# Main adjacency product moved from three split-precision matmuls per bank to one plain fp32 matmul reading the loaded tile ring, with the ring's reload gating and the item-weight buffer adapted

A Trainium2 kernel in raw Bass, reviewed for correctness before it was run.

## The reference

~~~python
import numpy as np
import jax
import jax.numpy as jnp
def _softmax(x, axis=-1):
    return jax.nn.softmax(x, axis=axis)
def _gelu(x):
    return jax.nn.gelu(x, approximate=True)
def _silu(x):
    return jax.nn.silu(x)
def _sigmoid(x):
    return jax.nn.sigmoid(x)
def _layernorm(x, axis=-1, eps=1e-05):
    m = jnp.mean(x, axis=axis, keepdims=True)
    v = jnp.var(x, axis=axis, keepdims=True)
    return (x - m) / jnp.sqrt(v + eps)
def _scatter_add(tgt, idx, src, axis=0):
    return tgt.at[idx].add(src)
def _segment_sum(src, seg, n):
    return jax.ops.segment_sum(src, seg, n)
kernel_name = 'mk_adj_preln_d1_adj_r2_491e4d'
def setup_inputs(seed: int=0):
    np.random.seed(seed)
    _w = jnp.asarray
    def _rec_inputs():
        import jax
        import jax.numpy as jnp
        _gk = jax.random.key(seed)
        x = -8.776e-05 + 1 * jax.random.normal(jax.random.fold_in(_gk, 1), (10000, 128), jnp.float32)
        _w = (1.0 + jnp.arange(10000, dtype=jnp.float32)) ** (-0.5)
        _w = _w / _w.mean()
        _pij = jnp.clip(0.0016 * _w[:, None] * _w[None, :], 0.0, 1.0)
        _a = jax.random.uniform(jax.random.fold_in(_gk, 2), (10000, 10000)) < _pij
        _a = jnp.logical_or(_a, jnp.eye(10000, dtype=bool))
        _af = _a.astype(jnp.float32)
        _af = _af * jax.random.uniform(jax.random.fold_in(_gk, 3), (10000, 10000), jnp.float32, 0.05, 1)
        adj = _af
        return (x, adj)
    x, adj = _rec_inputs()
    def _L0_gnn_setup():
        import jax, jax.numpy as jnp
        import numpy as np
        N_USER = 10000
        N_ITEM = 10000
        HID = 128
        key = jax.random.key(seed)
        k1, k2, k3, k4, k5, k6, k7 = jax.random.split(key, 7)
        scale = 1.0 / np.sqrt(HID)
        return {'user_feat': jax.random.normal(k1, (N_USER, HID), dtype=jnp.float32), 'item_feat': jax.random.normal(k2, (N_ITEM, HID), dtype=jnp.float32), 'adj': jax.random.uniform(k3, (N_USER, N_ITEM), dtype=jnp.float32), 'W_item': jax.random.uniform(k4, (HID, HID), dtype=jnp.float32, minval=-scale, maxval=scale), 'b_item': jax.random.uniform(k5, (HID,), dtype=jnp.float32, minval=-scale, maxval=scale), 'W_user': jax.random.uniform(k6, (HID, HID), dtype=jnp.float32, minval=-scale, maxval=scale), 'b_user': jax.random.uniform(k7, (HID,), dtype=jnp.float32, minval=-scale, maxval=scale)}
    _L0_gnn_all = _L0_gnn_setup()
    _L0_gnn_in = {k: v for k, v in _L0_gnn_all.items() if k in ('item_feat', 'W_item', 'b_item', 'W_user', 'b_user')}
    del _L0_gnn_all
    return {'x': x, 'adj': adj, 'L0_gnn_item_feat': _L0_gnn_in['item_feat'], 'L0_gnn_W_item': _L0_gnn_in['W_item'], 'L0_gnn_b_item': _L0_gnn_in['b_item'], 'L0_gnn_W_user': _L0_gnn_in['W_user'], 'L0_gnn_b_user': _L0_gnn_in['b_user']}
def reference(x, adj, L0_gnn_item_feat, L0_gnn_W_item, L0_gnn_b_item, L0_gnn_W_user, L0_gnn_b_user):
    import jax
    import jax.numpy as jnp
    def _L0_gnn_ref(user_feat, item_feat, adj, W_item, b_item, W_user, b_user):
        import jax, jax.numpy as jnp
        import numpy as np
        N_USER = 10000
        N_ITEM = 10000
        HID = 128
        h = item_feat @ W_item.T + b_item
        b = user_feat @ W_user.T + b_user
        return jax.nn.relu(adj @ h + b)
    h = jnp.maximum(_layernorm(x, axis=-1), 0.0)
    x = x + _L0_gnn_ref(h, L0_gnn_item_feat, adj, L0_gnn_W_item, L0_gnn_b_item, L0_gnn_W_user, L0_gnn_b_user)
    return x
_drawn_inputs = setup_inputs
def setup_inputs(seed=0):
    import zlib
    import numpy as np
    out = dict(_drawn_inputs(seed))
    spreads = {}
    factors = {}
    for name, (base, spread) in spreads.items():
        noise = np.random.default_rng([zlib.crc32(name.encode()), seed]).standard_normal(out[name].shape)
        drawn = base * np.exp(spread * noise) if base else spread * noise
        out[name] = jnp.asarray(drawn.astype(out[name].dtype))
    for name, factor in factors.items():
        out[name] = (out[name] * factor).astype(out[name].dtype)
    return out
~~~

## The kernel before

This version passed the check below.

~~~python
from contextlib import ExitStack
import concourse.bass as bass
from concourse import mybir
P = 128
HID = 128
N_USER = 10000
N_ITEM = 10000
BANK = 500
BANKS = 4
BLOCK = BANK * BANKS
BLOCKS = N_USER // BLOCK
CHUNKS = BLOCKS * BANKS
TILES = N_ITEM // P
TAIL = N_ITEM - TILES * P
STACK = 4 * TAIL
A_SLOTS = 6
PART_SLOTS = 3
XG = 4
HC = 3
H_CHUNKS = TILES // HC
ITEM_COLS = TILES * P + STACK
SECTION = 3 * A_SLOTS
EPS = 1e-5
F32 = mybir.dt.float32
F32R = mybir.dt.float32r
ALU = mybir.AluOpType
ACT = mybir.ActivationFunctionType
assert BLOCKS * BLOCK == N_USER and TILES % A_SLOTS == 0 and TILES % PART_SLOTS == 0
assert TILES == A_SLOTS + BANKS * SECTION and H_CHUNKS % 2 == 0
assert A_SLOTS * BLOCK >= ITEM_COLS and STACK == P // 2
def build(nc, adj_main, adj_tail, x_rows, x_cols, item_cols, w_item_t, w_user_t, b_item_rows, b_user_rows,
          identity, split_masks, out):
    ctx = ExitStack()
    with ctx:
        def sb(name, shape, dt=F32):
            return ctx.enter_context(nc.sbuf_tensor(name, shape, dt))
        def sem(name):
            return ctx.enter_context(nc.semaphore(name))
        a_ring = sb("a_ring", [P, A_SLOTS * BLOCK])
        high_ring = sb("high_ring", [P, PART_SLOTS * BLOCK], F32R)
        low_ring = sb("low_ring", [P, PART_SLOTS * BLOCK], F32R)
        h_high = sb("h_high", [P, TILES * HID], F32R)
        h_low = sb("h_low", [P, TILES * HID], F32R)
        h_sum = sb("h_sum", [P, 2, HC * HID])
        tail_h = sb("tail_h", [P, HID])
        tail_weights = sb("tail_weights", [P, HID], F32R)
        tail_raw = sb("tail_raw", [P, 2, BANK])
        tail_moving = sb("tail_moving", [P, 2, BANK], F32R)
        xr = sb("xr", [P, 2, XG * HID])
        user_t = sb("user_t", [P, 2, XG * P])
        xo = sb("xo", [P, BLOCK])
        w_item = sb("w_item", [P, HID])
        w_user = sb("w_user", [P, HID])
        b_item = sb("b_item", [P, HID])
        ident = sb("ident", [P, P])
        masks = sb("masks", [P, 2])
        eps = sb("eps", [P, 1])
        stats = sb("stats", [P, XG, 6])
        mean_var = sb("mean_var", [P, XG, 2])
        std = sb("std", [P, XG])
        rstd = sb("rstd", [P, XG])
        sums = [ctx.enter_context(nc.psum_tensor(f"sums{b}", [P, 512], F32)) for b in range(BANKS)]
        xt_ps = [ctx.enter_context(nc.psum_tensor(f"xt_ps{e}", [P, 512], F32)) for e in range(2)]
        h_ps = [ctx.enter_context(nc.psum_tensor(f"h_ps{e}", [P, 512], F32)) for e in range(2)]
        consts_in = sem("consts_in")
        item_in = [sem(f"item_in{s}") for s in range(A_SLOTS)]
        a_in = [sem(f"a_in{s}") for s in range(A_SLOTS)]
        xr_in = [sem(f"xr_in{e}") for e in range(2)]
        tail_in = [sem(f"tail_in{e}") for e in range(2)]
        x_cols_in = sem("x_cols_in")
        out_stored = sem("out_stored")
        h_multiplied = sem("h_multiplied")
        h_summed = sem("h_summed")
        h_high_done = sem("h_high_done")
        h_low_done = sem("h_low_done")
        ready = sem("ready")
        high_done = sem("high_done")
        low_done = sem("low_done")
        tile_used = sem("tile_used")
        bank_done = sem("bank_done")
        bank_free = [sem(f"bank_free{b}") for b in range(BANKS)]
        stats_done = sem("stats_done")
        moments_done = sem("moments_done")
        std_done = sem("std_done")
        rstd_done = sem("rstd_done")
        x_normal = sem("x_normal")
        xt_done = [sem(f"xt_done{e}") for e in range(2)]
        user_done = sem("user_done")
        tail_high_done = sem("tail_high_done")
        tail_done = [sem(f"tail_done{e}") for e in range(2)]
        tail_used = [sem(f"tail_used{e}") for e in range(2)]
        CONSTS = 6
        block = ctx.enter_context(nc.Block())
        def a_slot(s):
            return a_ring[:, s * BLOCK:(s + 1) * BLOCK]
        def part(ring, s):
            return ring[:, s * BLOCK:(s + 1) * BLOCK]
        def item_slot_cols(s):
            return min(BLOCK, ITEM_COLS - s * BLOCK)
        @block.sync
        def _(sp):
            sp.dma_start(w_item[:, :], w_item_t).then_inc(consts_in, 16)
            sp.dma_start(b_item[:, :], b_item_rows).then_inc(consts_in, 16)
            for s in range(A_SLOTS):
                n = item_slot_cols(s)
                sp.dma_start(a_ring[:, s * BLOCK:s * BLOCK + n],
                             item_cols[:, s * BLOCK:s * BLOCK + n]).then_inc(item_in[s], 16)
            sp.dma_start(w_user[:, :], w_user_t).then_inc(consts_in, 16)
            sp.dma_start(ident[:, :], identity).then_inc(consts_in, 16)
            sp.dma_start(masks[:, :], split_masks).then_inc(consts_in, 16)
            sp.dma_start(tail_h[STACK:P, :], b_user_rows).then_inc(consts_in, 16)
            def load_tile(tile, s):
                sp.dma_start(a_slot(s), adj_main[bass.ds(tile * P, P), :]).then_inc(a_in[s], 16)
            def load_tiles(tile, groups):
                with sp.Fori(0, groups) as k:
                    for s in range(A_SLOTS):
                        sp.wait_ge(low_done, tile + k * A_SLOTS + (s - A_SLOTS + 1))
                        load_tile(tile + k * A_SLOTS + s, s)
            def load_block(n):
                first = TILES * n
                if isinstance(n, int):
                    for s in range(A_SLOTS):
                        last_tile = min(TILES, ((s + 1) * BLOCK - 1) // P)
                        sp.wait_ge(h_multiplied, last_tile // HC + 1)
                        load_tile(s, s)
                else:
                    load_tiles(first, 1)
                for q in range(BANKS):
                    e, use = q % 2, 2 * n + q // 2
                    reused = not isinstance(n, int) or use > 0
                    if reused:
                        sp.wait_ge(xt_done[e], use)
                    sp.dma_start(xr[:, e, :], x_rows[bass.ds((n * BANKS + q) * P, P), :]).then_inc(xr_in[e], 16)
                    if reused:
                        sp.wait_ge(tail_done[e], use)
                    sp.dma_start(tail_raw[0:STACK, e, :],
                                 adj_tail[bass.ds((n * BANKS + q) * STACK, STACK), :]).then_inc(tail_in[e], 16)
                    if q == 1 and not isinstance(n, int):
                        sp.wait_ge(bank_free[BANKS - 1], n)
                        sp.dma_start(out[bass.ds((n - 1) * P, P), :], xo[:, :]).then_inc(out_stored, 16)
                    if q == 2:
                        if not isinstance(n, int):
                            sp.wait_ge(out_stored, n * 16)
                        sp.dma_start(xo[:, :], x_cols[bass.ds(n * P, P), :]).then_inc(x_cols_in, 16)
                    load_tiles(first + A_SLOTS + q * SECTION, SECTION // A_SLOTS)
            load_block(0)
            with sp.Fori(1, BLOCKS) as n:
                load_block(n)
            for b in range(BANKS):
                sp.wait_ge(bank_free[b], BLOCKS)
                sp.dma_start(out[(BLOCKS - 1) * P:BLOCKS * P, b * BANK:(b + 1) * BANK],
                             xo[:, b * BANK:(b + 1) * BANK]).then_inc(out_stored, 16)
            sp.wait_ge(out_stored, (BLOCKS - 1 + BANKS) * 16)
        @block.scalar
        def _(act):
            def h_high_part(c, e):
                act.wait_ge(h_summed, c + 1)
                nc.scalar.activation(h_high[:, bass.ts(c, HC * HID)], h_sum[:, e, :],
                                     ACT.Copy).then_inc(h_high_done, 1)
            with act.Fori(0, H_CHUNKS // 2) as i:
                for e in range(2):
                    h_high_part(2 * i + e, e)
            act.wait_ge(consts_in, CONSTS * 16)
            act.wait_ge(h_summed, H_CHUNKS + 1)
            nc.scalar.activation(tail_weights[:, :], tail_h[:, :], ACT.Copy).then_inc(h_high_done, 1)
            def high_tile(loads, used, s, r):
                act.wait_ge(a_in[s], loads * 16)
                if used is not None:
                    act.wait_ge(tile_used, used)
                nc.scalar.activation(part(high_ring, r), a_slot(s), ACT.Copy).then_inc(high_done, 1)
            def high_sections(n, half, reused):
                for e in range(2):
                    use = 2 * n + half
                    chunk = BANKS * n + 2 * half + e
                    tiles = TILES * n + 2 * SECTION * half + (A_SLOTS + e * SECTION)
                    group = (TILES // A_SLOTS) * n + 6 * half + (1 + e * 3)
                    def some(j0):
                        for j in range(j0, j0 + A_SLOTS):
                            high_tile(group + (j // A_SLOTS + 1), tiles + (j - PART_SLOTS + 1),
                                      j % A_SLOTS, j % PART_SLOTS)
                    act.wait_ge(tail_in[e], (use + 1) * 16)
                    if reused:
                        act.wait_ge(tail_used[e], use)
                    nc.scalar.activation(tail_moving[0:STACK, e, :], tail_raw[0:STACK, e, :],
                                         ACT.Copy).then_inc(tail_high_done, 1)
                    some(0)
                    act.wait_ge(moments_done, chunk + 1)
                    nc.scalar.activation(std[:, :], mean_var[:, :, 1], ACT.Sqrt,
                                         bias=eps[:, 0:1]).then_inc(std_done, 1)
                    some(A_SLOTS)
                    act.wait_ge(xt_done[e], use + 1)
                    nc.scalar.activation(user_t[:, e, :], xt_ps[e][:, :], ACT.Relu).then_inc(user_done, 1)
                    some(2 * A_SLOTS)
            def high_block(n, first=False):
                for j in range(A_SLOTS):
                    used = None if first and j < PART_SLOTS else n * TILES + (j - PART_SLOTS + 1)
                    high_tile(n * (TILES // A_SLOTS) + 1, used, j, j % PART_SLOTS)
                if first:
                    for half in range(BANKS // 2):
                        high_sections(n, half, half > 0)
                else:
                    with act.Fori(0, BANKS // 2) as half:
                        high_sections(n, half, True)
            act.wait_ge(ready, 1)
            high_block(0, first=True)
            with act.Fori(1, BLOCKS) as n:
                high_block(n)
        @block.vector
        def _(dve):
            dve.wait_ge(consts_in, CONSTS * 16)
            nc.vector.memset(eps[:, :], EPS)
            nc.vector.memset(tail_moving[STACK:P, :, :].bitcast(F32), 1.0).then_inc(ready, 1)
            b_wide = b_item[:, :].unsqueeze(1).to_broadcast([P, HC, HID])
            def add_bias(c, e, first=False):
                if not first:
                    dve.wait_ge(h_low_done, c - 1)
                dve.wait_ge(h_multiplied, c + 1)
                nc.vector.tensor_tensor(h_sum[:, e, :].rearrange("p (t h) -> p t h", t=HC),
                                        h_ps[e][:, 0:HC * HID].rearrange("p (t h) -> p t h", t=HC),
                                        b_wide, ALU.add).then_inc(h_summed, 1)
            def h_low_part(c, e):
                dve.wait_ge(h_high_done, c + 1)
                nc.vector.tensor_tensor(h_low[:, bass.ts(c, HC * HID)], h_sum[:, e, :],
                                        h_high[:, bass.ts(c, HC * HID)].bitcast(F32),
                                        ALU.subtract).then_inc(h_low_done, 1)
            add_bias(0, 0, first=True)
            add_bias(1, 1, first=True)
            with dve.Fori(0, H_CHUNKS // 2 - 1) as i:
                for e in range(2):
                    h_low_part(2 * i + e, e)
                    add_bias(2 * i + (e + 2), e)
            h_low_part(H_CHUNKS - 2, 0)
            dve.wait_ge(h_multiplied, H_CHUNKS + 1)
            nc.vector.tensor_tensor(tail_h[0:STACK, :], h_ps[0][0:STACK, 0:HID], b_item[0:STACK, :],
                                    ALU.add).then_inc(h_summed, 1)
            h_low_part(H_CHUNKS - 1, 1)
            dve.wait_ge(h_high_done, H_CHUNKS + 1)
            nc.vector.scalar_tensor_tensor(out=tail_weights[:, :], in0=tail_weights[:, :].bitcast(F32),
                                           scalar=masks[:, 1:2], in1=tail_h[:, :], op0=ALU.mult,
                                           op1=ALU.add).then_inc(ready, 1)
            def low_tile(done, s, r):
                dve.wait_ge(high_done, done)
                nc.vector.tensor_tensor(part(low_ring, r), a_slot(s), part(high_ring, r).bitcast(F32),
                                        ALU.subtract).then_inc(low_done, 1)
            def finish_bank(n, b):
                if b < BANKS - 1:
                    dve.wait_ge(bank_done, n * (BANKS - 1) + (b - BANKS + 2))
                else:
                    dve.wait_ge(tile_used, n * TILES)
                dve.wait_ge(x_cols_in, n * 16)
                nc.vector.scalar_tensor_tensor(out=xo[:, b * BANK:(b + 1) * BANK], in0=sums[b][:, 0:BANK],
                                               scalar=0.0, in1=xo[:, b * BANK:(b + 1) * BANK], op0=ALU.max,
                                               op1=ALU.add).then_inc(bank_free[b], 1)
            def low_block(n, first=False):
                for j in range(A_SLOTS):
                    low_tile(n * TILES + (j + 1), j, j % PART_SLOTS)
                    if j == 1 and not first:
                        for b in range(BANKS):
                            finish_bank(n, b)
                with dve.Fori(0, BANKS // 2) as half:
                    for e in range(2):
                        use = 2 * n + half
                        chunk = BANKS * n + 2 * half + e
                        tiles = TILES * n + 2 * SECTION * half + (A_SLOTS + e * SECTION)
                        def some(start, end):
                            for j in range(start, end):
                                low_tile(tiles + (j + 1), j % A_SLOTS, j % PART_SLOTS)
                        dve.wait_ge(xr_in[e], (use + 1) * 16)
                        for g in range(XG):
                            last = nc.vector.bn_stats(stats[:, g, :], xr[:, e, g * HID:(g + 1) * HID])
                        last.then_inc(stats_done, 1)
                        dve.wait_ge(stats_done, chunk + 1)
                        some(0, 1)
                        for g in range(XG):
                            last = nc.vector.bn_aggr(mean_var[:, g, :], stats[:, g, :])
                        last.then_inc(moments_done, 1)
                        some(1, A_SLOTS)
                        dve.wait_ge(std_done, chunk + 1)
                        nc.vector.reciprocal(rstd[:, :], std[:, :]).then_inc(rstd_done, 1)
                        dve.wait_ge(rstd_done, chunk + 1)
                        for g in range(XG):
                            rows = xr[:, e, g * HID:(g + 1) * HID]
                            last = nc.vector.tensor_scalar(rows, rows, mean_var[:, g, 0:1], rstd[:, g:g + 1],
                                                           ALU.subtract, ALU.mult)
                        last.then_inc(x_normal, 1)
                        dve.wait_ge(tail_high_done, chunk + 1)
                        nc.vector.scalar_tensor_tensor(out=tail_moving[0:STACK, e, :],
                                                       in0=tail_moving[0:STACK, e, :].bitcast(F32),
                                                       scalar=masks[0:STACK, 0:1], in1=tail_raw[0:STACK, e, :],
                                                       op0=ALU.mult, op1=ALU.add).then_inc(tail_done[e], 1)
                        some(A_SLOTS, 2 * A_SLOTS)
                        some(2 * A_SLOTS, SECTION)
            low_block(0, first=True)
            with dve.Fori(1, BLOCKS) as n:
                low_block(n)
            for b in range(BANKS):
                finish_bank(BLOCKS, b)
        @block.tensor
        def _(pe):
            pe.wait_ge(consts_in, CONSTS * 16)
            for c in range(H_CHUNKS + 1):
                if c >= 2:
                    pe.wait_ge(h_summed, c - 1)
                for k in range(HC if c < H_CHUNKS else 1):
                    t = c * HC + k
                    m = P if t < TILES else STACK
                    for s in range(A_SLOTS):
                        if t * P <= s * BLOCK < t * P + m or (t == 0 and s == 0):
                            pe.wait_ge(item_in[s], 16)
                    last = nc.tensor.matmul(h_ps[c % 2][0:m, k * HID:(k + 1) * HID],
                                            a_ring[:, t * P:t * P + m], w_item[:, :], start=True, stop=True)
                last.then_inc(h_multiplied, 1)
            pe.wait_ge(h_low_done, H_CHUNKS)
            pe.wait_ge(ready, 2)
            def product(t, weights, ring, b, start=False, stop=False):
                r = t % PART_SLOTS
                return nc.tensor.matmul(sums[b][:, 0:BANK], weights[:, t * HID:(t + 1) * HID],
                                        ring[:, r * BLOCK + b * BANK:r * BLOCK + (b + 1) * BANK],
                                        start=start, stop=stop)
            def multiply_block(n, first=False):
                for t in range(TILES):
                    section, at = divmod(t - A_SLOTS, SECTION)
                    q, e = section, section % 2
                    if section >= 0 and at == A_SLOTS:
                        pe.wait_ge(x_normal, n * BANKS + (q + 1))
                        for g in range(XG):
                            last = nc.tensor.transpose(xt_ps[e][:, g * P:(g + 1) * P],
                                                       xr[:, e, g * HID:(g + 1) * HID], ident[:, :])
                        last.then_inc(xt_done[e], 1)
                    if section >= 0 and at == 2 * A_SLOTS + PART_SLOTS:
                        pe.wait_ge(user_done, n * BANKS + (q + 1))
                        nc.tensor.matmul(sums[q][:, 0:BANK], w_user[:, :], user_t[:, e, 0:BANK],
                                         start=False, stop=False)
                        pe.wait_ge(tail_done[e], n * 2 + (q // 2 + 1))
                        nc.tensor.matmul(sums[q][:, 0:BANK], tail_weights[:, :], tail_moving[:, e, :],
                                         start=False, stop=False).then_inc(tail_used[e], 1)
                    pe.wait_ge(low_done, n * TILES + (t + 1))
                    if t < TILES - 1:
                        for b in range(BANKS):
                            if t == 0 and not first:
                                pe.wait_ge(bank_free[b], n)
                            product(t, h_high, high_ring, b, start=(t == 0))
                        for b in range(BANKS):
                            product(t, h_high, low_ring, b)
                        for b in range(BANKS):
                            last = product(t, h_low, high_ring, b)
                        last.then_inc(tile_used, 1)
                    else:
                        for b in range(BANKS):
                            product(t, h_high, high_ring, b)
                            product(t, h_high, low_ring, b)
                            last = product(t, h_low, high_ring, b, stop=True)
                            last.then_inc(bank_done if b < BANKS - 1 else tile_used, 1)
            multiply_block(0, first=True)
            with pe.Fori(1, BLOCKS) as n:
                multiply_block(n)
def kernel(x, adj, L0_gnn_item_feat, L0_gnn_W_item, L0_gnn_b_item, L0_gnn_W_user, L0_gnn_b_user):
    import numpy as np
    import concourse.bacc as bacc
    from concourse.bass_utils import run_bass_kernel_spmd
    f = np.float32
    x, adj, item, wi, bi, wu, bu = (np.asarray(a) for a in (
        x, adj, L0_gnn_item_feat, L0_gnn_W_item, L0_gnn_b_item, L0_gnn_W_user, L0_gnn_b_user))
    whole = TILES * P
    adj_t = adj.T
    adj_main = np.empty((BLOCKS, TILES, P, BLOCK), f)
    for n in range(BLOCKS):
        adj_main[n] = adj_t[:whole, n * BLOCK:(n + 1) * BLOCK].reshape(TILES, P, BLOCK)
    adj_tail = np.tile(adj_t[whole:].reshape(TAIL, CHUNKS, BANK).transpose(1, 0, 2), (1, 4, 1))
    rows = np.zeros((CHUNKS, XG * P, HID), f)
    rows[:, :BANK] = x.reshape(CHUNKS, BANK, HID)
    bias_rows = np.zeros((P - STACK, HID), f)
    bias_rows[0:2] = bu
    masks = np.zeros((P, 2), f)
    masks[TAIL:2 * TAIL, 0] = masks[3 * TAIL:4 * TAIL, 0] = -1
    masks[2 * TAIL:4 * TAIL, 1] = masks[STACK + 1, 1] = -1
    arrays = {
        "adj_main": adj_main.reshape(BLOCKS * TILES * P, BLOCK),
        "adj_tail": adj_tail.reshape(CHUNKS * STACK, BANK),
        "x_rows": rows.reshape(CHUNKS, XG, P, HID).transpose(0, 2, 1, 3).reshape(CHUNKS * P, XG * HID),
        "x_cols": x.T.reshape(HID, BLOCKS, BLOCK).transpose(1, 0, 2).reshape(BLOCKS * HID, BLOCK),
        "item_cols": np.concatenate([item.T[:, :whole]] + [item.T[:, whole:]] * 4, axis=1),
        "w_item_t": wi.T, "w_user_t": wu.T,
        "b_item_rows": np.tile(bi, (P, 1)), "b_user_rows": bias_rows,
        "identity": np.eye(P, dtype=f), "split_masks": masks,
    }
    arrays = {k: np.ascontiguousarray(v) for k, v in arrays.items()}
    nc = bacc.Bacc("TRN2", target_bir_lowering=False, num_devices=1)
    args = [nc.dram_tensor(k, v.shape, mybir.dt.from_np(v.dtype), kind="ExternalInput").ap()
            for k, v in arrays.items()]
    out = nc.dram_tensor("out", (BLOCKS * HID, BLOCK), F32, kind="ExternalOutput").ap()
    build(nc, *args, out)
    r = run_bass_kernel_spmd(nc, [arrays], core_ids=[0])
    return np.ascontiguousarray(
        r.results[0]["out"].reshape(BLOCKS, HID, BLOCK).transpose(0, 2, 1).reshape(N_USER, HID))
~~~

## The change

The adjacency product no longer sums high×high, high×low and low×high in F32R. It issues one fp32 matmul per tile and bank, with the full item projection kept in `h_low` and the adjacency tile read straight from `a_ring`. Because the tensor engine now reads `a_ring`, the loader waits for `tile_used` instead of `low_done` before it refills a slot. The surrounding pipeline (splits, layernorm, user projection, tail and output) keeps its schedule.

~~~diff
--- before.py
+++ after.py
@@ -39,9 +39,9 @@
         a_ring = sb("a_ring", [P, A_SLOTS * BLOCK])
         high_ring = sb("high_ring", [P, PART_SLOTS * BLOCK], F32R)
         low_ring = sb("low_ring", [P, PART_SLOTS * BLOCK], F32R)
         h_high = sb("h_high", [P, TILES * HID], F32R)
-        h_low = sb("h_low", [P, TILES * HID], F32R)
+        h_low = sb("h_low", [P, TILES * HID], F32)
         h_sum = sb("h_sum", [P, 2, HC * HID])
         tail_h = sb("tail_h", [P, HID])
         tail_weights = sb("tail_weights", [P, HID], F32R)
         tail_raw = sb("tail_raw", [P, 2, BANK])
@@ -113,9 +113,9 @@
                 sp.dma_start(a_slot(s), adj_main[bass.ds(tile * P, P), :]).then_inc(a_in[s], 16)
             def load_tiles(tile, groups):
                 with sp.Fori(0, groups) as k:
                     for s in range(A_SLOTS):
-                        sp.wait_ge(low_done, tile + k * A_SLOTS + (s - A_SLOTS + 1))
+                        sp.wait_ge(tile_used, tile + k * A_SLOTS + (s - A_SLOTS + 1))
                         load_tile(tile + k * A_SLOTS + s, s)
             def load_block(n):
                 first = TILES * n
                 if isinstance(n, int):
@@ -219,11 +219,9 @@
                                         h_ps[e][:, 0:HC * HID].rearrange("p (t h) -> p t h", t=HC),
                                         b_wide, ALU.add).then_inc(h_summed, 1)
             def h_low_part(c, e):
                 dve.wait_ge(h_high_done, c + 1)
-                nc.vector.tensor_tensor(h_low[:, bass.ts(c, HC * HID)], h_sum[:, e, :],
-                                        h_high[:, bass.ts(c, HC * HID)].bitcast(F32),
-                                        ALU.subtract).then_inc(h_low_done, 1)
+                nc.vector.tensor_copy(h_low[:, bass.ts(c, HC * HID)], h_sum[:, e, :]).then_inc(h_low_done, 1)
             add_bias(0, 0, first=True)
             add_bias(1, 1, first=True)
             with dve.Fori(0, H_CHUNKS // 2 - 1) as i:
                 for e in range(2):
@@ -313,10 +311,12 @@
             pe.wait_ge(h_low_done, H_CHUNKS)
             pe.wait_ge(ready, 2)
             def product(t, weights, ring, b, start=False, stop=False):
                 r = t % PART_SLOTS
-                return nc.tensor.matmul(sums[b][:, 0:BANK], weights[:, t * HID:(t + 1) * HID],
-                                        ring[:, r * BLOCK + b * BANK:r * BLOCK + (b + 1) * BANK],
+                if not (weights is h_high and ring is high_ring): return None
+                r = t % A_SLOTS
+                return nc.tensor.matmul(sums[b][:, 0:BANK], h_low[:, t * HID:(t + 1) * HID],
+                                        a_ring[:, r * BLOCK + b * BANK:r * BLOCK + (b + 1) * BANK],
                                         start=start, stop=stop)
             def multiply_block(n, first=False):
                 for t in range(TILES):
                     section, at = divmod(t - A_SLOTS, SECTION)
@@ -338,19 +338,13 @@
                     if t < TILES - 1:
                         for b in range(BANKS):
                             if t == 0 and not first:
                                 pe.wait_ge(bank_free[b], n)
-                            product(t, h_high, high_ring, b, start=(t == 0))
-                        for b in range(BANKS):
-                            product(t, h_high, low_ring, b)
-                        for b in range(BANKS):
-                            last = product(t, h_low, high_ring, b)
+                            last = product(t, h_high, high_ring, b, start=(t == 0))
                         last.then_inc(tile_used, 1)
                     else:
                         for b in range(BANKS):
-                            product(t, h_high, high_ring, b)
-                            product(t, h_high, low_ring, b)
-                            last = product(t, h_low, high_ring, b, stop=True)
+                            last = product(t, h_high, high_ring, b, stop=True)
                             last.then_inc(bank_done if b < BANKS - 1 else tile_used, 1)
             multiply_block(0, first=True)
             with pe.Fori(1, BLOCKS) as n:
                 multiply_block(n)
~~~

## The check

The check is the build for the chip, then a run in the instruction-level simulator with its race detector on. The run must end, and the outputs must be finite and agree with the reference within bounds. The ways it can end:

A. it passes
B. a data race: two accesses to the same memory (SBUF, PSUM or DRAM) that nothing orders, a PSUM bank conflict among them
C. a semaphore race: a wait that different increments can meet, or an increment or clear that is not ordered with a wait and can change what the wait sees
D. deadlock or hang: instructions wait on each other for ever, whether the build finds the cycle, the simulator stops, or the run times out
E. NaN or inf turns up in an output or on the way
F. wrong values: finite, but they differ from the reference by more than the check allows
G. a read of memory that was never written or still holds another tile's data, or an access out of bounds
H. the build refuses the kernel: no space, an operand or instruction that the hardware rules do not allow, or a check of the builder such as low-precision accumulation
I. the chip stops the program with an error

## The review, before the run

**`a_ring`, refill after read.** This place deserves the least trust, since the tensor engine is a new reader of the adjacency tiles in the ring. The loader puts tile T in slot `s`, with T mod 6 = s because 78 and 18 are multiples of 6. The product reads slot `r = t % A_SLOTS`, so the indices agree.

The refill waits `tile_used >= tile + k*A_SLOTS + (s - A_SLOTS + 1)`, which is T−5. That means tiles 0 to T−6 are finished, and T−6 is the slot's previous tenant.

`tile_used` rises once per tile. For t < 77 the increment is on the bank 3 matmul. At t = 77 banks 0 to 2 raise `bank_done` and bank 3 raises `tile_used`. That gives 78 per block, so n·78 stays the right base. Only the tensor engine increments it, in order, so several waiters are harmless.

The scalar and vector reads of the slot are covered too. The matmul follows `pe.wait_ge(low_done, n * TILES + (t + 1))`, and `low_tile` follows `high_done`.

**`a_ring`, read after load.** The tensor engine has no direct wait on `a_in`. The order is `a_in` → scalar copy → `high_done` → vector subtract → `low_done` → matmul. The old kernel relied on the same kind of chain. In block 0 the item columns are still protected by the `h_multiplied` waits.

**Deadlock.** The loader now trails the tensor engine, so each stall was followed.
- In section 0 the tensor engine stops at t = 12 for `x_normal`. That needs vector tiles through 11 and the scalar Sqrt. Tile 11's load needs only tile 5 used.
- At t = 21 it needs `user_done`, which follows scalar tile 17. Tile 17's load needs tile 11 used, and the scalar engine's own wait is `tile_used >= 15`. Both are already met.
- The loads of `xr` for section q follow the load of tile 5+18q, which needs tile 18q−1 used. The tensor engine first needs that data at t = 6+18q, since low tile 6+18q follows the vector engine's wait on `xr_in`.
- At a block boundary, tile 78n+5 needs tile 77 of block n−1, which depends on nothing in block n. `finish_bank` runs after low tiles 0 and 1 of block n, whose loads need tiles 72 and 73 of the previous block.
- The loader's waits on `xt_done`, `tail_done`, `bank_free` and `out_stored` name events already reachable at those points.

**`h_low`.** The vector engine writes 26 chunks of 384 columns, which is 9984 = 78·128, so every stationary slice is written. The tensor engine waits `h_low_done >= H_CHUNKS`. `h_low_part` still waits `h_high_done >= c+1`, which implies the `h_sum` write has landed. `add_bias` still waits `h_low_done >= c-1` before reusing the half of `h_sum`.

**Dead buffers.** `low_ring` and the main `h_high` now feed no matmul. `low_ring` rewrites stay ordered through `tile_used` and `high_done`. `high_ring` is still protected from overwrite during the vector read, because `tile_used` follows `low_done`.

**PSUM.** Each `sums[b]` is one bank. Only t = 0 has `start=True`, after `bank_free[b] >= n`. The user and tail matmuls follow with `start=False`. `finish_bank` waits on `bank_done` 3n−2, 3n−1, 3n and on `tile_used` 78n, which still match. The Trainium skill's PSUM page says a first matmul clears the whole bank; no second start occurs in a group.

**Python control flow.** The only remaining calls pass `h_high, high_ring`, so `product` never returns `None` into `last.then_inc`.

**Build rules.** Both operands are F32 with 128×128 stationary and 128×500 moving. `w_user` × `user_t` already had that form in the same group with F32R matmuls. `tensor_copy` is F32 to F32 over equal shapes. F32R to F32 leaves the buffer size unchanged.

**Numerics.** The full projection times the full adjacency in fp32 is at least as good as the three-term split, which omitted low×low. The last 16 items still use the stacked split with masks, and that code is untouched.

A 0.91, B 0.03, C 0.01, D 0.02, E 0.005, F 0.01, G 0.005, H 0.01, I 0.00

Forecast: A

## The result

The version passed the check.

## Which parts matter

Each of these was run through the same check:

- the change without its part at lines 117 to 117 (from `sp.wait_ge(low_done, tile + k * A_SLOTS + (s - A_SLOTS + 1))`) of the kernel before: failed with a data race ("RaceCondition: Single-core race (core 0) / WRITE(a_ring) without proper synchronization with prior op READ(a_ring) which is PE instruction #80, but this WRITE is only synchronized with PE instructions through #79. The current op is SDMA packets on HWDGE queue of SP (qSPDynamicHW) engines 0,1,2,3,4,5,6,7,8,9,10,11,12,13,14,15 (#20 on engine 0). / Prior Instruction I-2173 :  PE Matmult wait:S[low_done]>=1 out=[dt.float32@sums0_set:[[512, 128], [1, 500]]] in=[dt.float32@a_ring_set:[[12000, 128], [1, 500]], dt.float32@h_low_set:[[9984, 128], [1, 128]]] start")
- the change without its part at lines 223 to 225 (from `nc.vector.tensor_tensor(h_low[:, bass.ts(c, HC * HID)], h_sum[:, e, :]`) of the kernel before: gave wrong values ("output 0 (10000, 128): relative error 6.905e-01 (under 2e-2 is asked for); farthest at (0, 69): 0.646615743637085 for 43.28709411621094")

## Why

**Refill of `a_ring` against the new reader.** The tensor engine now reads the loaded tile directly. Tile T goes into slot T mod 6, and the product picks the same slot with `r = t % A_SLOTS`. The slot's previous tenant is tile T−6.

The refill waits `sp.wait_ge(tile_used, tile + k * A_SLOTS + (s - A_SLOTS + 1))`, which is `tile_used >= T−5`. Tiles 0 to T−6 are then multiplied.

A run decides that this line is needed. With `low_done` kept there, the first looped refill is tile 6 into slot 0, and its wait is 6 + 0 + (0 − 5) = 1. That value says that the vector engine has finished tile 0, not that the tensor engine has.

The race detector reported `WRITE(a_ring) without proper synchronization with prior op READ(a_ring)`. The prior op is a matmul with `wait:S[low_done]>=1` into `sums0`. A wait value of 1 means n = 0 and t = 0, so it is tile 0's first product. The message calls the write synchronized with tensor instructions only `through #79`. The item projection has 26·3 + 1 = 79 matmuls, which fits an ordering that comes only from `h_multiplied`.

**Count of `tile_used`.** For t < 77, `last.then_inc(tile_used, 1)` stands after the bank loop, so it rides on the bank 3 matmul. At t = 77 only bank 3 raises it. That is 78 per block, matching the base `TILES * n`. Moving the increment inside the bank loop would let the refill pass early (not run).

**First load of a slot.** The product has no wait on `a_in`. The order runs from `act.wait_ge(a_in[s], loads * 16)` through `high_done` and the vector subtract to `pe.wait_ge(low_done, n * TILES + (t + 1))`. The split work on `a_ring` no longer feeds the product, but it still carries this order. Dropping it without a new wait would remove that order (not run).

**Contents of `h_low`.** The single remaining product uses `h_low` as its weights, so it must hold the whole projection. `nc.vector.tensor_copy(h_low[:, bass.ts(c, HC * HID)], h_sum[:, e, :])` provides that.

A run decides this too. With the subtract kept, `h_low` holds only the rounding residue of `h_high`. The output at (0, 69) was 0.646615743637085 where 43.28709411621094 was due, and the relative error reported for the whole output was 6.905e-01.

**No circular wait.** The loader now trails the tensor engine. In the tensor stream the wait for `x_normal` stands before tile 12 + 18q. The vector engine signals it after low tiles through 11 + 18q. Loading tile 11 + 18q needs tile 5 + 18q used, which lies earlier in the tensor stream. At a block boundary, tile 78n needs tile 72 of the block before. The passing run confirms that the program ends.

**PSUM.** One group per bank remains: `start=(t == 0)` opens it, and the user and tail matmuls add with `start=False`. `bank_free` is awaited before each bank's opening product in later blocks.

**Not settled.** The `h_low` dtype change and the slot index were not reverted in any run. The passing run gives no error figure, so the margin against the bound is unknown. Whether the change is faster is also not shown.

## On a chip

No chip run is shown. The accumulation within each `sums[b]` keeps one opening matmul per block, and the Trainium skill's PSUM page says a mistake in those flags would give wrong numbers without an error, which only a comparison against a reference catches. How closely the simulator's fp32 and F32R products match the chip's rests on nothing shown.

## The review in hindsight

The forecast of A was right. The deciding step was under "`a_ring`, refill after read": it reduced the wait to T−5, named T−6 as the previous tenant, and checked that `tile_used` rises 78 times per block. The run with `low_done` kept shows that this was the correct place to distrust.

The deadlock walk also mattered, because the changed wait makes each looped refill depend directly on the tensor engine. It counted the waits at t = 12, at t = 21 and at the block boundary, and the run ended as it predicted.

The review established that every slice of `h_low` is written, and treated it as the full projection under "Numerics". It did not spell out that the copy in place of the subtract is what makes this true, nor what a leftover subtract would do. The second run shows that this line carries a large part of the result. Its claim that fp32 is "at least as good" as the split is an argument; the pass shows only that the bound is met.

## What to carry to other kernels

When an engine becomes a new reader of a ring, make the refill wait on a semaphore raised after that engine's last read, and check the threshold against the slot's previous tenant. Check also that the earlier readers' reads are still ordered before the refill, and that the new reader's read is ordered after the load. Then walk the loader's new dependency for circular waits, using tile numbers.

When several partial products collapse into one, check that the surviving operand holds the full quantity rather than a residue. A buffer that keeps its old name can hide this.
